# A change to a kernel

A Trainium2 kernel in raw Bass. Each change is traced through the code before it is run; then its result is given, and at the end why.

## The inputs

The reference program's inputs, by name, type and shape:

~~~text
x: float32 [4, 1024, 256]
ctx_768: float32 [4, 77, 192]
mask_BxS2_bk0: bool [4, 77]
L0_xattn_ln_x_g: float32 [192]
L0_xattn_ln_x_b: float32 [192]
L0_xattn_ln_l_g: float32 [256]
L0_xattn_ln_l_b: float32 [256]
L0_xattn_qn_g: float32 [64]
L0_xattn_kn_g: float32 [64]
L0_xattn_Wq: float32 [256, 256]
L0_xattn_Wkv: float32 [512, 192]
L0_xattn_Wlkv: float32 [512, 256]
L0_xattn_Wo: float32 [256, 256]
L0_xattn_bo: float32 [256]
L0_ffn_gate_w: float32 [64, 256]
L0_ffn_gate_bias: float32 [64]
L0_ffn_w_gate: float32 [64, 256, 128]
L0_ffn_w_up: float32 [64, 256, 128]
L0_ffn_w_down: float32 [64, 128, 256]
~~~

## The kernel

This version passes the check below. Parts that the changes do not touch are left out, as marked.

~~~python
from contextlib import ExitStack
import numpy as np
import concourse.bass as bass
from concourse import mybir
F32 = mybir.dt.float32
F32R = mybir.dt.float32r
BF16 = mybir.dt.bfloat16
U32 = mybir.dt.uint32
I32 = mybir.dt.int32
U8 = mybir.dt.uint8
ALU = mybir.AluOpType
ACT = mybir.ActivationFunctionType
AX = mybir.AxisListType
P = 128
B, S, D = 4, 1024, 256
NCTX, DCTX = 77, 192
H, DH = 4, 64
PR = H // 2
TPB = S // P
QT = 4
QW = QT * P
NKT = TPB + 1
NCP = NCTX + 1
NK = S + NCP
VW = DH + 1
VP = 3 * DH
NSC = 3
E, TOPK, G, TG, CAP = 64, 8, 8, 4, 256
EG = E // G
I = 128
ROUTE_SCALE = 2.5
NTOK = B * S
DUMP = CAP
ROW = D + 1 + E
LN_EPS = 1e-5
RMS_EPS = 1e-8
BIG = 1e30
MAGIC = 0x5F3759DF
SIDE = 3
RING = 8
PLANES = 3
JOIN_PARTS = 4
W_FREE = (16, 22, 39)
W_BUFS = W_FREE[-1]
NPR = 3
KEY_PAIRS = (NKT + 1) // 2
NORMED = {(B - 1, 0): ((0, 2), (2, 4)), (B - 1, 1): ((0, 2), (2, 3), (3, 4))}
CHOSEN = {(B - 1, 0): ((0, 2), (2, 4))}
BY_QUERIES = ((B - 1, 1),)
def key_order(b):
    return (0, 1, 2, 3, 4, 5, 6, 7, TPB) if b == 0 else (4, 5, 6, 7, 0, 1, 2, 3, TPB)
COST = {"z": {"act": 0.6}, "ln_turn": {"pe": 0.25, "act": 0.95}, "qk": {"pe": 1.75, "act": 1.2},
        "v": {"pe": 0.9, "act": 0.4, "dve": 0.7}, "rs": {"dve": 0.7}, "norm": {"pool": 1.8}, "norm_q": {"pool": 1.5},
        "hi": {"act": 1.7}, "lo": {"pool": 1.3}, "ql": {"pool": 1.8}, "q_turn": {"pe": 0.45, "act": 0.6},
        "k_turn": {"pe": 0.45, "act": 0.6}, "kv_done": {}, "stats": {"dve": 0.9}, "x_next": {},
        "max": {"pe": 0.45, "dve": 1.4}, "max_ctx": {"pe": 0.95, "dve": 1.0}, "mask_ctx": {"dve": 1.3}, "neg": {"dve": 0.4},
        "qb": {"pe": 0.9, "act": 1.2}, "residual": {"pool": 3.2}, "proj": {"pe": 0.9, "dve": 1.1}, "store": {},
        "hn_scale": {"dve": 0.7}, "hn": {"act": 0.6}, "hn_turn": {"pe": 0.25, "act": 0.4},
        "logits": {"pe": 0.45, "act": 0.25}, "gates": {"dve": 0.9}, "group_sums": {"dve": 2.2}, "groups": {"dve": 0.9},
        "mask_groups": {"dve": 1.4}, "bar_groups": {"dve": 0.45}, "best": {"dve": 0.9},
        "replace": {"dve": 1.2}, "chosen": {"dve": 0.45}, "count": {"dve": 0.8}, "pos": {"pe": 0.6, "dve": 0.9},
        "slots": {"dve": 1.5}, "slot_ids": {"dve": 0.4}, "weights": {"dve": 1.2}, "scale_weights": {"dve": 0.65},
        "scat": {"pool": 1.3}, "scale": {"dve": 2.3}, "lag": {}}
SCORES, VALUES, COPIES = {"pe": 0.95, "act": 1.2}, {"pe": 1.75}, {"act": 2.4}
SLOT = 2.4
STATS_PIECES = 9
CHOICE = ("gates", "group_sums", "groups", "mask_groups", "bar_groups", "best", "replace", "chosen",
          "count", "pos", "slots", "slot_ids", "weights", "scale_weights")
CHOICE_TIME = {"gates": 0.9, "group_sums": 2.2, "groups": 0.85, "mask_groups": 1.4, "bar_groups": 0.45,
               "best": 0.75, "replace": 1.2, "chosen": 0.45, "count": 0.9, "pos": 0.9, "slots": 1.4, "slot_ids": 0.4,
               "weights": 1.2, "scale_weights": 0.65}
ENGINES = ("pe", "act", "dve", "pool", "sp")
UNITS = {"ln_turn": (1, "act"), "qk": (1, "act"), "v": (1, "act"), "q_turn": (1, "act"), "k_turn": (1, "act"),
         "max": (2, "dve"), "max_ctx": (2, "dve"), "qb": (2, "act"), "proj": (1, "dve"), "hn_turn": (1, "act"),
         "logits": (1, "act"), "pos": (1, "dve")}
PATIENCE = 0.3
FILLS = 5
HALF_SCATTERS = 16 * QT * TOPK
PHASE = 2 * NKT * PR
KEY_PACE = 4
ROOM = 1
LAST_MAXIMA = ((0, 12), (17, 29), (33, 50))
LAST_ROUTES = ((0, 0, 37), (0, 2, 43), (1, 0, 56))
ROUTE_PACE = 6
START = -60
class Plan:
    def __init__(self):
        self.tasks, self.steps, self.blocks = [], [], []
        self.slots, self.load, self.at, self.newest, self.last_scatter = {}, {}, {}, {}, 0
        order = [(b, x, pr) for b in range(B) for x in range(2) for pr in range(PR)]
        n_slots = PHASE * 2 * B
        for g in range(n_slots):
            self.fill(g, SCORES if g % 2 == 0 else VALUES)
            if g % (2 * NKT) == 2 * NKT - 1:
                self.fill(g, COPIES)
        self.keys(0, START, START, 3)
        self.maxima((0, 0, 0), START, -3)
        for n, blk in enumerate(order[1:]):
            self.scales(order[n], 2 * NKT * (n + 1))
        self.put(("residual", 0, 0), 0)
        for b in range(B):
            a = 2 * PHASE * b
            for n, blk in enumerate([(b, 0, 1), (b, 1, 0), (b, 1, 1)]):
                first, due = LAST_MAXIMA[n] if b == B - 1 else (2 * NKT * n, 2 * NKT * (n + 1) - 4)
                self.maxima(blk, a + first, a + due)
            if b + 1 < B:
                self.stats(b + 1, a - 10 if b else a)
                self.keys(b + 1, a, a + PHASE, KEY_PACE)
                self.maxima((b + 1, 0, 0), a + PHASE + 2 * NKT, a + 2 * PHASE - 4)
            for x in range(2):
                if (b, x) not in ((0, 0), (B - 1, 1)):
                    self.route((b, 0) if x else (b - 1, 1), a + PHASE * x + 4)
        for x, q, at in LAST_ROUTES:
            rows_made = self.row_tasks(B - 1, x, q, q + 2)
            if q:
                last = rows_made.index(("hn", B - 1, x, QT - 1)) + 1
                rows_made[last:last] = [("store", B - 1, x), ("residual", B - 1, 1)]
            for n, t in enumerate(rows_made + self.choice_tasks(B - 1, x, q, q + 2)):
                self.slots.setdefault(n_slots - 2 * PHASE + at + n // ROUTE_PACE, []).append(t)
        for g in range(START, 0):
# ... lines 121 to 144 left out
    def fill(self, g, cost):
        for e, c in cost.items():
            at = g
            while c > 0:
                have = self.load.get((e, at), 0.0)
                part = min(c, max(SLOT - have, 0.0))
                self.load[(e, at)] = have + part
                c -= part
                at += 1
    def put(self, t, first, after=(), room=ROOM):
        first = max([first, self.newest.get(t[0], first)] + [self.at[k] + hop for k, hop in after])
        cost = COST[t[0]]
        def over(g):
            return max([0.0] + [self.load.get((e, g), 0.0) + c - SLOT for e, c in cost.items()])
        g = min(range(first, first + room + 1), key=over)
        self.slots.setdefault(g, []).append(t)
        for e, c in cost.items():
            self.load[(e, g)] = self.load.get((e, g), 0.0) + c
        self.at[t] = self.newest[t[0]] = g
        return g
    def chain(self, tasks, first, after=(), pace=0):
        for n, t in enumerate(tasks):
            self.put(t, first + int(pace * n), after)
            after = [(t, 0 if n + 1 < len(tasks) and set(COST[tasks[n + 1][0]]) == set(COST[t[0]]) else 1)]
        return after
    def scales(self, blk, first):
        self.chain([("scale", *blk, q) for q in range(2)], first + 1, pace=2)
    def stats(self, b, first):
        self.put(("x_next", b), first, [(("z", b - 1, TPB), 1)])
        self.chain([("stats", b, n) for n in range(STATS_PIECES)], first, [(("x_next", b), 4)])
# ... lines 175 to 207 left out
        after = [(("neg", *self.last_blk), 1)] if first > 0 else []
# ... lines 209 to 215 left out
    def route(self, half, first):
# ... lines 217 to 226 left out
        pace = 1.0 if half < (B - 2, 1) and x else 0.5
        for n in range(QT * TOPK):
            self.last_scatter = first + int(pace * n)
            self.slots.setdefault(self.last_scatter, []).append(("scat", b, x, n // TOPK, n % TOPK))
    def add(self, kind, *args):
        if kind == "scores":
            self.steps.append(args)
            if args[3] == 0:
                self.blocks.append(args[:3])
        self.tasks.append((kind, *args))
    def row_tasks(self, b, x, q0, q1):
        out = [("proj", b, x, t) for t in range(q0, q1)]
        out += [("hn_scale", b, x, n, q0, q1) for n in range(4)]
        out += [("hn", b, x, t) for t in range(q0, q1)]
        for t in range(q0, q1):
            out.append(("hn_turn", b, x, t))
            if t > q0:
                out.append(("logits", b, x, t - 1))
        return out + [("logits", b, x, q1 - 1)]
    def choice_tasks(self, b, x, q0, q1):
        return [(kind, b, x, q0, q1) for kind in CHOICE] + [("scat", b, x, q, k) for q in range(q0, q1)
                                                             for k in range(TOPK)]
    def route_tasks(self, b, x):
        out = [t for tiles in NORMED.get((b, x), ((0, QT),)) for t in self.row_tasks(b, x, *tiles)]
        last = out.index(("hn", b, x, QT - 1))
        out[last + 1:last + 1] = [("store", b, x), ("residual", b, 1) if x == 0 else ("residual", b + 1, 0)]
        for part in CHOSEN.get((b, x), ((0, QT),)):
            out += [(kind, b, x, *part) for kind in CHOICE]
        return out
    def normed_with(self, b, x, q):
        return next(k for k in NORMED.get((b, x), ((0, QT),)) if k[0] <= q < k[1])
    def needs(self, t):
        kind = t[0]
        def made(b, j, each=NKT, of=1):
            return each * b + key_order(b).index(j) // of
        def tile_at(at):
            return at // NKT, key_order(at // NKT)[at % NKT]
        if kind in ("z", "ln_turn", "qk", "v", "q_turn", "k_turn"):
            b, j = t[1:]
            at, pair = made(b, j), made(b, j, KEY_PAIRS, 2)
            two_before = tile_at(at - 2) if at >= 2 else None
            mine = key_order(b).index(j) // 2
        if kind == "z":
# ... lines 270 to 373 left out
        elif kind == "hn":
            b, x, q = t[1:]
            yield "act", 0.42, [("hn_scale", b, x, 3, *self.normed_with(b, x, q), "dve")] + (
                [("scat", b - 1, x, QT - 1, TOPK - 1, "pool", 3.5)] if b else [])
        elif kind == "hn_turn":
            n = self.rank[t]
# ... lines 380 to 386 left out
        elif kind in CHOICE:
# ... lines 388 to 398 left out
            if kind == "slot_ids" and b and not q0:
                done.append(("scat", b - 1, x, QT - 1, TOPK - 1, "pool", 3.5))
            yield "dve", CHOICE_TIME[kind] * (0.36 + 0.16 * (q1 - q0)), done
        elif kind == "scat":
            b, x, q, k = t[1:]
            q0, q1 = self.part_of[(b, x, q)]
            yield "pool", 1.29, [("slot_ids", b, x, q0, q1, "dve"), ("scale_weights", b, x, q0, q1, "dve"),
                                 ("hn", b, x, q, "act")] + (
                                     [("values", *self.steps[self.paced(*t[1:])], "pe")] if self.paced(*t[1:]) else [])
        elif kind == "scores":
            n = self.step_no[t[1:]]
# ... lines 410 to 443 left out
    def behind(self, t, e):
        if t == ("residual", 0, 0) and e == "pool":
            return [("qb", 0, 0, 0, "act")]
        if t == ("stats", 1, 0):
            return [("neg", 0, 0, 0, "dve")]
        if e == "pe" and t[0] == "max" and t[1:4] == (0, 0, 0) and t[5] == 0:
            return [("ln_turn", 0, TPB, "pe")]
        if e == "pe" and t[0] in ("max", "max_ctx") and t[1:4] == (0, 0, 1):
            return [("qb", 0, 0, 0, "pe")]
        return []
    def paced(self, b, x, q, k):
        if (b, x) < (B - 2, 0):
            return NKT * PR * (2 * b + x + 2) + (TOPK * q + k) // 2
    def normed(self, at):
        b, pair = at // KEY_PAIRS, at % KEY_PAIRS
        return ("norm_q" if pair < KEY_PAIRS - 1 else "norm", b, pair, "pool")
    def schedule(self):
# ... lines 461 to 470 left out
        for n, t in enumerate(tasks):
            parts = list(self.needs(t))
            for e, time, done in parts:
                done = done + self.behind(t, e)
                if e == "pe" and t[0] in UNITS:
                    done = done + [(*k, -time) for other, _, need in parts if other == UNITS[t[0]][1] for k in need
                                   if k != (*t, "pe") and type(k[-1]) is str]
                queues[e].setdefault(t[0], []).append((n, t, time, done))
        for e in ENGINES:
# ... lines 480 to 482 left out
        self.order = {e: [] for e in ENGINES}
        banks = [None] * SIDE
        filled = 0
        self.units = []
        def ready(e, n, t, time, done):
            at = free[e]
            for k in done:
                late = 0.06
                if type(k[-1]) is float:
                    k, late = k[:-1], k[-1]
                if k not in end:
                    return None
                at = max(at, end[k] + late)
            if e == "pe" and t[0] in UNITS:
                for i in range(UNITS[t[0]][0]):
                    last = banks[(filled + i) % SIDE]
                    if last:
                        if last not in end:
                            return None
                        at = max(at, end[last] + 0.06)
            return at
        best = {}
        while any(queues[e] for e in ENGINES):
            for e in ENGINES:
                if e in best:
                    continue
                can = [(ready(e, *k[-1]), k[-1]) for k in queues[e].values()]
                can = [k for k in can if k[0] is not None]
                if can:
                    soon = min(k[0] for k in can)
                    best[e] = min((k for k in can if k[0] <= soon + PATIENCE), key=lambda k: k[1][0])
            e = min(best, key=lambda k: best[k][0])
            at, (n, t, time, done) = best[e]
            queues[e][t[0]].pop()
            if not queues[e][t[0]]:
                del queues[e][t[0]]
            free[e] = end[(*t, e)] = at + time
            self.order[e].append(t)
            if e == "pe" and t[0] in UNITS:
                count, by = UNITS[t[0]]
                for i in range(count):
                    banks[filled % SIDE] = (*t, by)
                    filled += 1
                self.units += [t] if count == 1 else [(*t, i) for i in range(count)]
            best = {}
        self.end = end
def build(nc, a, out):
    with ExitStack() as ctx:
        def sem(name):
            return ctx.enter_context(nc.semaphore(name))
        slot_rows = nc.dram_tensor("slot_rows", [E * CAP, ROW], F32).ap()
        sums = [nc.dram_tensor(f"sum{n}", [NTOK + DUMP, D], F32).ap() for n in range(1, PLANES)]
        names = ["x_loaded", "ctx_loaded", "wqkv_in", "wkvx_in", "qk_g_in", "misc_in", "mask_loaded", "mask_made", "ctx_masked",
                 "const_made", "empty_made", "pads_made", "filled", "vec_step", "pool_step", "stats_done", "z_made", "unit_full",
                 "emptied_act", "emptied_vec", "squares_summed", "rs_made", "normed", "hi_made", "lo_made", "ql_made",
                 "kb_copied0", "kb_copied1", "neg_made", "scores_full", "probs_made", "values_done",
                 "o_copied", "o_scaled", "xres_loaded", "xres_based", "x2_stored", "hn_scaled", "hn_made", "sel_made",
                 "slots_made", "rows_made", "scattered0", "scattered1",
                 *[f"w_early{n}" for n in range(3)], *[f"w_loaded{n}" for n in range(W_BUFS)],
                 *[f"x_in{n}" for n in range(RING)], "rows_turned", "turned_copied", "gate_up", "silu_made", "h_made",
                 "y_full", "y_made", *[f"added{n}" for n in range(PLANES)], *[f"sums{n}_in" for n in range(JOIN_PARTS)],
                 *[f"out{n}_in" for n in range(JOIN_PARTS)], "summed", "stored_out"]
        program(nc, a, out, slot_rows, sums, {n: sem(n) for n in names}, ctx)
def rsqrt(v, link, x, shifted, y, t, pieces=range(4)):
    if 0 in pieces:
        link(v.tensor_scalar(shifted, x.bitcast(U32), 1, None, ALU.logical_shift_right))
        link(v.tensor_scalar(y.bitcast(I32), shifted, -1.0, float(MAGIC), ALU.mult, ALU.add))
    for n in pieces:
        if n > 0:
            link(v.scalar_tensor_tensor(t, y, -0.5, y, ALU.mult, ALU.mult))
            link(v.tensor_tensor(t, t, x, ALU.mult))
            link(v.scalar_tensor_tensor(y, t, 1.5, y, ALU.add, ALU.mult))
def layernorm_stats(v, link, s, m, b, piece):
    eps_v, scale, scale2, half, shifted = (m[n] for n in ("st_v", "ln_s", "st_r", "st_t", "st_i"))
    mean, var = m["mv"][:, :, 0], m["mv"][:, :, 1]
    lat = slice(0, TPB)
    if piece < 3:
        if piece == 0:
            v.wait_ge(s["x_loaded"], 16 * (b + 1))
            v.wait_ge(s["ctx_loaded"], 16 * (b + 1))
        for j in range(3 * piece, 3 * piece + 3):
            src = m["xin"][:, j, :] if j < TPB else m["xctx"][:]
            rj = P if j < TPB else NCTX
            i = v.bn_stats(m["bn"][0:rj, j, :], src)
        link(i)
    elif piece == 3:
        for j in range(NKT):
            rj = P if j < TPB else NCTX
            i = v.bn_aggr(m["mv"][0:rj, j, :], m["bn"][0:rj, j, :])
        link(i)
    elif piece == 4:
        link(v.tensor_scalar(eps_v[:], var, LN_EPS, None, ALU.add))
        rsqrt(v, link, eps_v[:], shifted[:], scale[:], half[:], (0, 1))
    elif piece == 5:
        rsqrt(v, link, eps_v[:], shifted[:], scale[:], half[:], (2, 3))
    elif piece == 6:
        link(v.tensor_tensor(eps_v[:, lat], scale[:, lat], scale[:, lat], ALU.mult))
        link(v.tensor_tensor(eps_v[:, lat], eps_v[:, lat], var[:, lat], ALU.mult))
        link(v.tensor_scalar(eps_v[:, lat], eps_v[:, lat], LN_EPS, None, ALU.add))
        rsqrt(v, link, eps_v[:, lat], shifted[:, lat], scale2[:, lat], half[:, lat], (0,))
    elif piece == 7:
# ... lines 584 to 588 left out
def program(nc, a, out, slot_rows, sums, s, ctx):
    def sb(name, shape, dt=F32):
        return ctx.enter_context(nc.sbuf_tensor(name, shape, dt))
    with ExitStack() as first:
        def sb_first(name, shape, dt=F32):
            return first.enter_context(nc.sbuf_tensor(name, shape, dt))
        pool_mem = sb_first("pool", [P, PR * NKT * VP + TPB * D + 4 * 2 * D])
        K = [sb_first("K0", [P, H, NK], F32R), sb_first("K1", [P, H, NK], F32R)]
# ... lines 597 to 629 left out
    V = [pool_mem[:, 0:x_at].rearrange("p (g t d) -> p g t d", g=PR, t=NKT), V1[:]]
# ... lines 631 to 665 left out
    ps_s = ctx.enter_context(nc.psum_tensor("ps_s", [P, NSC, QW], F32))
    ps_o = ctx.enter_context(nc.psum_tensor("ps_o", [P, 2, QW], F32))
    ps_u = ctx.enter_context(nc.psum_tensor("ps_u", [P, SIDE, 512], F32))
    m = locals()
    def parts(t, count, size):
        return [t[:, size * n:size * (n + 1)] for n in range(count)]
# ... lines 672 to 687 left out
    slots_dram = slot_rows.rearrange("(e p t) r -> e p t r", p=P, t=2)
    plan = Plan()
    units, steps, blocks = plan.units, plan.steps, plan.blocks
    unit_no = {u: i for i, u in enumerate(units)}
    step_no = {u: i for i, u in enumerate(steps)}
# ... lines 693 to 695 left out
    pos_units = [u for u in units if u[0] == "pos"]
    scaled_no = {(t[4], *t[1:3]): n for n, t in enumerate(t for t in plan.tasks if t[0] == "hn_scale" and t[3] == 3)}
    part_no = {(*u[1:3], q): n for n, u in enumerate(pos_units) for q in range(u[3], u[4])}
    def owner(u):
        return "vec" if UNITS[u[0]][1] == "dve" else "act"
    emptied = [0] * len(units)
    for e in ("act", "dve"):
        n = 0
        for t in plan.order[e]:
            if t[0] in UNITS and UNITS[t[0]][1] == e:
                for u in [t] if UNITS[t[0]][0] == 1 else [(*t, i) for i in range(2)]:
                    n += 1
                    emptied[unit_no[u]] = n
    def bank(u):
        return ps_u[:, unit_no[u] % SIDE, :]
    def wait_full(eng, u):
        eng.wait_ge(s["unit_full"], unit_no[u] + 1)
    def wait_empty(eng, u):
        eng.wait_ge(s["emptied_" + owner(u)], emptied[unit_no[u]])
    def wait_block(eng, blk):
        eng.wait_ge(s["values_done"], NKT * (block_no[blk] + 1))
    def rows_of(j):
        return P if j < TPB else NCTX
    def queries(b, x):
        return (Q0, QL0) if x == 0 else (Q1[b % 2], QL1[b % 2])
    quarters = st[:].rearrange("p c a (g e) d -> p (c a g) (e d)", e=2).rearrange("p k (f d) -> p k f d", f=4)
    def of_block(b, x, n, k):
        return (k // 2, 2 * n + k % 2) if (b, x) in BY_QUERIES else (n, k)
    def raw_pairs(at):
        return raw[:, at % 2].rearrange("p c a (g e) d -> p (c a g) e d", e=2)
    def made(b, j, each=NKT, of=1):
        return each * b + key_order(b).index(j) // of
    def of_tiles(pair):
        return slice(0, 4 * PR) if pair < KEY_PAIRS - 1 else slice(2 * PR, 3 * PR)
    def ql_count(at):
        return (KEY_PAIRS - 1) * (at // KEY_PAIRS) + min(at % KEY_PAIRS + 1, KEY_PAIRS - 1)
    def keys_of(pair):
        return slice(2 * PR, of_tiles(pair).stop)
    def norms(r, at, pair):
        flat = r[:, at % 2].rearrange("p c a h -> p (c a h)")
        return flat if pair < KEY_PAIRS - 1 else flat[:, 2 * H:3 * H]
# ... lines 737 to 739 left out
    with ExitStack() as inner, nc.Block() as block:
        inner.enter_context(nc.allow_non_contiguous_dma(reason="small constants"))
        @block.sync
        def _(sp):
            def fill_slots(half):
                mine = slice(half * E // 2, (half + 1) * E // 2)
                sp.dma_start(slot_rows.rearrange("(e p t) r -> p e (t r)", p=P, t=2)[:, mine, :],
                             empty.rearrange("p t r -> p (t r)").unsqueeze(1).to_broadcast([P, E // 2, 2 * ROW])
                             ).then_inc(s["filled"], 16)
            def copy_kb(b, pr):
                for h in range(2 * pr, 2 * pr + 2):
                    high = slice(0, DH) if h % 2 == 0 else slice(DH, 2 * DH)
                    sp.dma_start(Kb[0:DH, h, 0:NK].bitcast(F32), K[b % 2][high, h, :].bitcast(F32)
                                 ).then_inc(s[f"kb_copied{pr}"], 16)
# ... lines 754 to 768 left out
            fill_slots(0)
            for t in plan.order["sp"]:
                kind = t[0]
                if kind == "kv_done":
# ... lines 773 to 791 left out
                        copy_kb(b + 1, 1)
                    if b == B - 2:
                        sp.wait_ge(s["z_made"], NKT * B)
                        sp.wait_ge(s["lo_made"], KEY_PAIRS * B)
                        sp.wait_ge(s["ql_made"], (KEY_PAIRS - 1) * B)
                        for e in range(W_FREE[0]):
                            sp.dma_start(w_at[e], a["wexp"][e]).then_inc(s["w_early0"], 16)
                elif kind == "o_copy" and t[1:] == (B - 1, 0, PR - 1):
                    wait_block(sp, t[1:])
                    sp.wait_ge(s["squares_summed"], NKT * B)
                    for e in range(W_FREE[0], W_FREE[1]):
                        sp.dma_start(w_at[e], a["wexp"][e]).then_inc(s["w_early1"], 16)
                elif kind == "store":
                    b, x = t[1:]
                    wait_empty(sp, ("proj", b, x, QT - 1))
                    sp.dma_start(out_dram[b][:, QT * x:QT * x + QT, :], xres[:]).then_inc(s["x2_stored"], 16)
                elif kind == "residual":
                    b, x = t[1:]
                    before = 2 * b + x
                    if before:
                        sp.wait_ge(s["x2_stored"], 16 * before)
                        sp.wait_ge(s["hn_made"], QT * before)
                    sp.dma_start(xres[:], x_dram[b][:, QT * x:QT * x + QT, :]).then_inc(s["xres_loaded"], 16)
                elif kind == "x_next":
                    b = t[1]
                    sp.wait_ge(s["z_made"], NKT * b)
                    sp.dma_start(xin, x_dram[b]).then_inc(s["x_loaded"], 16)
                    sp.dma_start(xctx[:], a["ctx"][b]).then_inc(s["ctx_loaded"], 16)
            wait_block(sp, (B - 1, 1, PR - 1))
            for e in range(W_FREE[1], W_FREE[2]):
                sp.dma_start(w_at[e], a["wexp"][e]).then_inc(s["w_early2"], 16)
            def load_rows(e):
                sp.dma_start(xr[e % RING], slots_dram[e]).then_inc(s[f"x_in{e % RING}"], 16)
            for x in range(2):
                sp.wait_ge(s[f"scattered{x}"], B * HALF_SCATTERS)
            sp.wait_ge(s["x2_stored"], 16 * 2 * B)
            for e in range(RING):
                load_rows(e)
            for e in range(RING, E):
                sp.wait_ge(s["y_made"], e - RING + 1)
                load_rows(e)
                later = e - RING + W_BUFS
                if later < E:
                    sp.dma_start(w_at[later % W_BUFS], a["wexp"][later]).then_inc(s[f"w_loaded{later % W_BUFS}"], 16)
            plane_v = [k[0:NTOK, :].rearrange("(n p t) d -> n p (t d)", p=P, t=NTOK // P // JOIN_PARTS)
                       for k in (out, *sums)]
            for plane in (*range(1, PLANES), 0):
                sp.wait_ge(s[f"added{plane}"], 32 * len(range(plane, E, PLANES)))
                for n in range(JOIN_PARTS):
                    sp.dma_start(sum_at[plane][n], plane_v[plane][n]).then_inc(
                        s[f"sums{n}_in" if plane else f"out{n}_in"], 16)
            for n in range(JOIN_PARTS):
                sp.wait_ge(s["summed"], n + 1)
                sp.dma_start(plane_v[0][n], sum_at[0][n]).then_inc(s["stored_out"], 16)
            sp.wait_ge(s["stored_out"], 16 * JOIN_PARTS)
        @block.gpsimd
        def _(pool):
            n_pool = 0
            def link(ins):
                nonlocal n_pool
                n_pool += 1
                ins.then_inc(s["pool_step"], 1)
                pool.wait_ge(s["pool_step"], n_pool)
            link(pool.memset(ident[:], 0.0))
            pool.affine_select(out=ident[:], in_=ident[:], compare_op=ALU.not_equal, fill=1.0, base=0,
                               pattern=[[-1, P]], channel_multiplier=1).then_inc(s["const_made"], 1)
            pool.memset(rows[1][:], 0.0)
            link(pool.memset(empty, 0.0))
            pool.iota(empty[:, :, D:D + 1], pattern=[[P, 2], [0, 1]], base=NTOK, channel_multiplier=1,
                      allow_small_or_imprecise_dtypes=True).then_inc(s["empty_made"], 1)
            pool.wait_ge(s["empty_made"], 1)
            link(pool.memset(Kb[DH:VW, :, :].bitcast(F32), 1.0))
            link(pool.memset(K[1][:, :, NK - 1:NK].bitcast(F32), 0.0))
            pool.memset(K[0][:, :, NK - 1:NK].bitcast(F32), 0.0).then_inc(s["pads_made"], 1)
            for v_ in V:
                pool.memset(v_[:, :, :, DH:2 * DH], 1.0).then_inc(s["pads_made"], 1)
            link(pool.memset(ones[:], 1.0))
            pool.affine_select(out=tri[:], in_=ones[:], compare_op=ALU.is_gt, fill=0.0, base=0, pattern=[[1, P]],
                               channel_multiplier=-1)
            pool.iota(slot_base[:], pattern=[[CAP, E]], base=1, channel_multiplier=0,
                      allow_small_or_imprecise_dtypes=True)
            pool.iota(token_id[:], pattern=[[P, TPB]], base=0, channel_multiplier=1,
                      allow_small_or_imprecise_dtypes=True).then_inc(s["const_made"], 1)
            def scatter(b, x, q, k):
                n = part_no[(b, x, q)]
                if k == 0:
                    pool.wait_ge(s["slots_made"], n + 1)
                    pool.wait_ge(s["rows_made"], n + 1)
                    pool.wait_ge(s["hn_made"], QT * (2 * b + x) + q + 1)
                    pool.wait_ge(s["filled"], 16 * FILLS)
                if plan.paced(b, x, q, k) and k % 2 == 0:
                    pool.wait_ge(s["values_done"], plan.paced(b, x, q, k) + 1)
                pool.indirect_dma_start(
                    out=slot_rows, out_offset=bass.IndirectOffsetOnAxis(ap=slot_idx[x][:, q, k:k + 1], axis=0),
                    in_=rows[x][:, q, :], in_offset=None, bounds_check=E * CAP - 1,
                    oob_is_err=False).then_inc(s[f"scattered{x}"], 16)
            for t in plan.order["pool"]:
                kind = t[0]
                if kind == "norm":
                    b, pair = t[1:]
                    at = KEY_PAIRS * b + pair
                    rows_ = raw[:, at % 2].rearrange("p c a h d -> p (c a h) d")
                    if pair == KEY_PAIRS - 1:
                        rows_ = rows_[:, 2 * H:3 * H, :]
                    y = norms(rs_y, at, pair)
                    pool.wait_ge(s["rs_made"], at + 1)
                    i = pool.tensor_tensor(rows_, rows_, y.unsqueeze(2).to_broadcast([P, y.shape[1], DH]), ALU.mult)
                    if pair == KEY_PAIRS - 1:
                        i.then_inc(s["normed"], 1)
                    else:
                        link(i)
                elif kind == "norm_q":
                    b, pair = t[1:]
                    at = KEY_PAIRS * b + pair
                    mine = raw[:, at % 2, 0].rearrange("p a h d -> p a (h d)")
                    if at == 0:
                        pool.wait_ge(s["pads_made"], 2)
                    pool.tensor_tensor(mine, mine, gam[:].rearrange("p h d -> p (h d)").unsqueeze(1).to_broadcast(
                        [P, 2, H * DH]), ALU.mult).then_inc(s["normed"], 1)
                elif kind == "lo":
                    b, pair = t[1:]
                    at = KEY_PAIRS * b + pair
                    mine = keys_of(pair)
                    pool.wait_ge(s["hi_made"], at + 1)
                    pool.tensor_tensor(quarters[:, mine, 1:3, :], raw_pairs(at)[:, mine],
                                       quarters[:, mine, 0:4:3, :].bitcast(F32), ALU.subtract
                                       ).then_inc(s["lo_made"], 1)
                elif kind == "ql":
                    b, pair = t[1:]
                    at = KEY_PAIRS * b + pair
# ... lines 922 to 942 left out
            for e in range(E):
# ... lines 944 to 946 left out
                for t in range(2):
                    pool.indirect_dma_start(
                        out=(out, *sums)[e % PLANES],
                        out_offset=bass.IndirectOffsetOnAxis(ap=row_ids[:, e % RING, t:t + 1], axis=0),
                        in_=y_out[e % RING][:, t, :], in_offset=None, bounds_check=NTOK + DUMP - 1, oob_is_err=True,
                        compute_op=ALU.add).then_inc(s[f"added{e % PLANES}"], 16)
        @block.tensor
        def _(pe):
            def free_bank(u):
                if unit_no[u] >= SIDE:
                    wait_empty(pe, units[unit_no[u] - SIDE])
            pe.wait_ge(s["const_made"], 1)
            for t in plan.order["pe"]:
                kind = t[0]
                if t in unit_no:
# ... lines 962 to 1040 left out
                elif kind == "scores":
# ... lines 1042 to 1050 left out
                    for hh in range(2):
# ... lines 1052 to 1055 left out
                        if (b, x) in BY_QUERIES:
                            for e in range(2):
                                h, mine = 2 * hh + e, slice(2 * P * e, 2 * P * (e + 1))
                                pe.matmul(dst[:, mine], K[b % 2][:, h, kt * P:kt * P + rk],
                                          queries(b, x)[0][:, h, 2 * P * pr:2 * P * (pr + 1)], start=(e == 0),
                                          stop=False, skip_group_check=True)
                                i = pe.matmul(dst[:, mine], Kb[:, h, kt * P:kt * P + rk],
                                              qbT[block_no[(b, x, pr)] % 2][:, hh, mine], start=False, stop=(e == 1),
                                              skip_group_check=True)
                            i.then_inc(s["scores_full"], 1)
                            continue
                        pe.matmul(dst, K[b % 2][:, h, kt * P:kt * P + rk], queries(b, x)[0][:, h, :], start=True,
                                  stop=False)
                        pe.matmul(dst, Kb[:, h, kt * P:kt * P + rk], qbT[block_no[(b, x, pr)] % 2][:, hh, :],
                                  start=False, stop=True).then_inc(s["scores_full"], 1)
                elif kind == "values":
                    b, x, pr, kt = t[1:]
# ... lines 1073 to 1117 left out
                elif kind == "pos":
# ... lines 1119 to 1123 left out
                    for tile in range(first, end):
                        dst = bank(t)[:, tile * E:(tile + 1) * E]
                        pe.matmul(dst, tri[:], selb[:, tile, :], start=(tile == first), stop=False,
                                  skip_group_check=True)
                        i = pe.matmul(dst, ones[:], carry[:, tile, :], start=False, stop=(tile == end - 1),
                                      skip_group_check=True)
                    i.then_inc(s["unit_full"], 1)
            def turn(e):
                pe.wait_ge(s[f"x_in{e % RING}"], 16 * (e // RING + 1))
                if e >= 2:
                    pe.wait_ge(s["turned_copied"], e - 1)
                for k in range(2):
                    for t in range(2):
                        i = pe.transpose(ps_x[:, e % 2, k, t * P:(t + 1) * P], xr[e % RING][:, t, k * P:(k + 1) * P],
                                         ident[:])
                i.then_inc(s["rows_turned"], 1)
# ... lines 1140 to 1154 left out
            def down(e):
                pe.wait_ge(s["h_made"], e + 1)
                if e >= 2:
                    pe.wait_ge(s["y_made"], e - 1)
                for t in range(2):
                    i = pe.matmul(ps_y[:, e % 2, t, :], hid[e % 2][:, t * P:(t + 1) * P],
                                  w_at[e % W_BUFS][:, 4 * I:4 * I + D], start=True, stop=True)
                i.then_inc(s["y_full"], 1)
# ... lines 1163 to 1172 left out
        def _(act):
            for t in plan.order["act"]:
# ... lines 1175 to 1224 left out
                elif kind == "hi":
# ... lines 1226 to 1228 left out
                    if at:
                        wait_full(act, ("k_turn", b, key_order(b)[2 * pair - 1]) if pair else ("k_turn", b - 1, TPB))
                        c, before = (b, pair - 1) if pair else (b - 1, KEY_PAIRS - 2)
                        wait_full(act, ("q_turn", c, key_order(c)[2 * before + 1]))
                        act.wait_ge(s["ql_made"], ql_count(at - 1))
                    if pair < KEY_PAIRS - 1:
# ... lines 1235 to 1269 left out
                    for hh in range(2):
                        u = 2 * n + hh
                        act.wait_ge(s["scores_full"], u + 1)
                        if kt < TPB:
                            act.activation(probs[:, n % NPR, hh, :], ps_s[:, u % NSC, :], ACT.Exp
                                           ).then_inc(s["probs_made"], 1)
                        else:
                            act.activation(probs[0:rk, n % NPR, hh, :], ps_s[0:rk, u % NSC, :], ACT.Exp,
                                           bias=mask_bias[:, b:b + 1]).then_inc(s["probs_made"], 1)
                elif kind == "o_copy":
                    b, x, pr = t[1:]
                    n = block_no[t[1:]]
                    wait_block(act, t[1:])
                    if pr == 0 and n:
                        wait_full(act, ("proj", *blocks[n - 1][:2], QT - 1))
                    if n:
                        act.wait_ge(s["o_scaled"], 2 * n)
                    for hh in range(2):
                        mine, other = slice(DH * hh, DH * (hh + 1)), slice(DH * (1 - hh), DH * (2 - hh))
                        if (b, x) in BY_QUERIES:
                            act.activation(oT[mine, :, 2 * P * pr:2 * P * (pr + 1)],
                                           ps_o[mine, hh, :].rearrange("p (g q) -> p g q", g=PR), ACT.Copy)
                        else:
                            act.activation(oT[mine, pr, :], ps_o[mine, hh, :], ACT.Copy)
                        i = act.activation(den[mine, :], ps_o[other, hh, :], ACT.Copy)
                    i.then_inc(s["o_copied"], 1)
                elif kind == "hn":
                    b, x, tile = t[1:]
                    if tile == plan.normed_with(b, x, tile)[0]:
                        act.wait_ge(s["hn_scaled"], scaled_no[plan.normed_with(b, x, tile)[0], b, x] + 1)
                    if tile == 0:
                        if b == 0:
                            act.wait_ge(s["filled"], 16 * FILLS)
                        else:
                            act.wait_ge(s[f"scattered{x}"], HALF_SCATTERS * b)
                    act.activation(rows[x][:, tile, 0:D], xres[:, tile, :], ACT.Identity,
                                   scale=c_y[:, tile:tile + 1], bias=c_nb[:, tile:tile + 1]).then_inc(s["hn_made"], 1)
                elif kind == "hn_turn":
                    n = turn_units.index(t)
                    if n >= 2:
                        wait_full(act, logit_units[n - 2])
                    act.activation(hnT[:, n % 2, :, :], bank(t)[:, 0:2 * P].rearrange("p (c q) -> p c q", c=2),
                                   ACT.Copy).then_inc(s["emptied_act"], 1)
                elif kind == "logits":
                    b, x, tile = t[1:]
                    if tile == 0 and 2 * b + x:
                        act.wait_ge(s["sel_made"], part_no[(b, 0, QT - 1) if x else (b - 1, 1, QT - 1)] + 1)
                    act.activation(th[:, tile, :], bank(t)[:, 0:E], ACT.Tanh, scale=0.5
                                   ).then_inc(s["emptied_act"], 1)
            def copy(e):
                act.wait_ge(s["rows_turned"], e + 1)
                if e >= 2:
                    act.wait_ge(s["gate_up"], e - 1)
                act.activation(xT[e % 2], ps_x[:, e % 2, :, :], ACT.Copy).then_inc(s["turned_copied"], 1)
            def gate_of(e):
                act.wait_ge(s["gate_up"], e + 1)
                if e >= 2:
                    act.wait_ge(s["h_made"], e - 1)
                act.activation(silu[e % 2], ps_g[:, e % 2, 0, :], ACT.Silu).then_inc(s["silu_made"], 1)
            copy(0)
            copy(1)
            gate_of(0)
            for e in range(1, E):
                if e < E - 1:
                    copy(e + 1)
                gate_of(e)
        @block.vector
        def _(v):
            n_vec = 0
            def link(ins):
                nonlocal n_vec
                n_vec += 1
                ins.then_inc(s["vec_step"], 1)
                v.wait_ge(s["vec_step"], n_vec)
# ... lines 1344 to 1355 left out
            link(v.memset(kept[:, :, NCTX:NCP], 0))
            v.tensor_scalar(masked[:], kept[:], 0.0, None, ALU.is_equal).then_inc(s["mask_made"], 1)
            n_part = 0
            for t in plan.order["dve"]:
# ... lines 1360 to 1415 left out
                elif kind == "neg":
# ... lines 1417 to 1420 left out
                    if (b, x) in BY_QUERIES:
                        i = v.tensor_scalar(queries(b, x)[1][:, :, 2 * pr:2 * pr + 2, DH].rearrange(
                            "p (g i) t -> p g i t", i=2), mx[:].rearrange("p i (g t) -> p g i t", g=PR), -1.0, None, ALU.mult)
                    else:
                        i = v.tensor_scalar(queries(b, x)[1][:, 2 * pr:2 * pr + 2, :, DH:VW], mx[:].unsqueeze(3), -1.0,
                                            None, ALU.mult)
                    i.then_inc(s["neg_made"], 1)
                elif kind == "scale":
# ... lines 1429 to 1447 left out
                elif kind == "hn_scale":
                    b, x, piece, q0, q1 = t[1:]
                    mine = slice(q0, q1)
                    if piece == 0:
                        if 2 * b + x and q0 == 0:
                            v.wait_ge(s["hn_made"], QT * (2 * b + x))
                        link(v.tensor_scalar(c_v[:, mine], mvC[:, mine, 1], LN_EPS, None, ALU.add))
                    rsqrt(v, link, c_v[:, mine], c_i[:, mine], c_y[:, mine], c_t[:, mine], (piece,))
                    if piece == 3:
# ... lines 1457 to 1494 left out
                elif kind == "best":
                    for q in range(*t[3:]):
                        i = v.max(v8[:, q, :], sfc[:, q, :])
                    link(i)
                elif kind == "replace":
                    for q in range(*t[3:]):
                        i = v.match_replace(rep[:, q, :], v8[:, q, :], sfc[:, q, :], -3e38)
                    link(i)
                elif kind == "chosen":
                    link(v.tensor_tensor(selb[:, tiles, :], rep_, sfc_, ALU.not_equal))
                elif kind == "count":
                    for q in range(*t[3:]):
                        i = v.tensor_tensor(carry[:, q + 1, :], carry[:, q, :], selb[:, q, :], ALU.add)
                        if q < tiles.stop - 1:
                            link(i)
                    i.then_inc(s["sel_made"], 1)
                elif kind == "pos":
                    if n_part == 1:
                        v.wait_ge(s["const_made"], 2)
                    pos = bank(t).rearrange("p (q e) -> p q e", e=E)[:, tiles, :]
                    link(v.tensor_tensor(key_, pos, slot_base[:].unsqueeze(1).to_broadcast([P, n_tiles, E]), ALU.add))
                    v.scalar_tensor_tensor(rep_, pos, float(CAP), selb[:, tiles, :], ALU.is_lt, ALU.mult
                                           ).then_inc(s["emptied_vec"], 1)
                elif kind == "slots":
                    wait_empty(v, ("pos", *t[1:]))
                    v.wait_ge(s["sel_made"], n_part)
                    if tiles.stop == QT:
                        link(v.tensor_copy(carry[:, 0, :], carry[:, QT, :]))
                    link(v.tensor_tensor(key_, key_, rep_, ALU.mult))
                    for q in range(*t[3:]):
                        i = v.max(k8[:, q, :], key[:, q, :])
                    link(i)
                elif kind == "slot_ids":
                    if b and tiles.start == 0:
                        v.wait_ge(s[f"scattered{x}"], HALF_SCATTERS * b)
                    link(v.tensor_scalar(adj[:, tiles, :], k8[:, tiles, :], 0.0, 1e6, ALU.is_equal, ALU.mult))
                    v.scalar_tensor_tensor(slot_idx[x][:, tiles, :], k8[:, tiles, :], -1.0, adj[:, tiles, :], ALU.add,
                                           ALU.add).then_inc(s["slots_made"], 1)
                elif kind == "weights":
                    link(v.tensor_tensor(wsel_, sc_, selb[:, tiles, :], ALU.mult))
                    link(v.tensor_reduce(wden_, wsel_, AX.X, ALU.add))
                    link(v.tensor_scalar(wden_, wden_, 1e-20, None, ALU.add))
                    link(v.reciprocal(wden_, wden_))
                elif kind == "scale_weights":
                    link(v.scalar_tensor_tensor(rows[x][:, tiles, D + 1:ROW], wsel_, ROUTE_SCALE,
                                                wden_.unsqueeze(2).to_broadcast([P, n_tiles, E]), ALU.mult, ALU.mult))
                    ids = slice(QT * x + tiles.start, QT * x + tiles.stop)
                    v.tensor_copy(rows[x][:, tiles, D:D + 1], token_id[:, ids].unsqueeze(2)).then_inc(s["rows_made"], 1)
                    if x == 1 and tiles.stop == QT:
                        v.wait_ge(s["rows_made"], n_part)
                        link(v.tensor_scalar(token_id[:], token_id[:], float(S), None, ALU.add))
            def hidden(e):
                v.wait_ge(s["silu_made"], e + 1)
                if e >= 2:
                    v.wait_ge(s["y_full"], e - 1)
                v.tensor_tensor(hid[e % 2], silu[e % 2], ps_g[:, e % 2, 1, :], ALU.mult).then_inc(s["h_made"], 1)
            def weigh(e):
                r = e % RING
                v.wait_ge(s["y_full"], e + 1)
                if e >= RING:
                    v.wait_ge(s[f"added{(e - RING) % PLANES}"], 32 * ((e - RING) // PLANES + 1))
                for t in range(2):
                    v.tensor_scalar(y_out[r][:, t, :], ps_y[:, e % 2, t, :], xr[r][:, t, D + 1 + e:D + 2 + e], None, ALU.mult)
                v.tensor_copy(row_ids[:, r, :].unsqueeze(2), xr[r][:, :, D:D + 1]).then_inc(s["y_made"], 1)
            hidden(0)
            for e in range(1, E):
                hidden(e)
                weigh(e - 1)
            weigh(E - 1)
# ... lines 1564 to 1570 left out
def kernel(x, ctx_768, mask_BxS2_bk0, L0_xattn_ln_x_g, L0_xattn_ln_x_b, L0_xattn_ln_l_g, L0_xattn_ln_l_b,
# ... lines 1572 to 1575 left out
    def chunks(wt, rows):
        return wt.reshape(-1, rows, wt.shape[-1]).transpose(1, 0, 2)
# ... lines 1578 to 1598 left out
    }
    nc = bacc.Bacc("TRN2", target_bir_lowering=False, num_devices=1, dynamic_dma_scratch_size=4096)
    arrays, aps = {}, {}
    for name, value in data.items():
        arrays[f"in_{name}"] = np.ascontiguousarray(value)
        aps[name] = nc.dram_tensor(f"in_{name}", value.shape, mybir.dt.from_np(value.dtype),
                                   kind="ExternalInput").ap()
    out = nc.dram_tensor("out_rows", (NTOK + DUMP, D), F32, kind="ExternalOutput").ap()
# ... lines 1607 to 1610 left out
~~~

## The check

Each version is built for the chip and then run in the instruction-level simulator with its race detector on. The run must end, and the outputs must be finite and agree with the reference within bounds. A version can fail by a data race, a semaphore race, a deadlock, NaN or inf, wrong values, a read of memory that it has not written, or a refusal by the build. The simulator fills memory that was never written with NaN and refuses most reads of bytes that still belong to an earlier tile.

## Change 1, to the kernel above

~~~diff
--- before.py
+++ after.py
@@ -881,6 +881,9 @@
                     pool.wait_ge(s["filled"], 16 * FILLS)
                 if plan.paced(b, x, q, k) and k % 2 == 0:
                     pool.wait_ge(s["values_done"], plan.paced(b, x, q, k) + 1)
+                if plan.paced(b, x, q, k) is None and TOPK * q + k >= 2:
+                    before = HALF_SCATTERS * b + 16 * (TOPK * q + k - 1)
+                    pool.wait_ge(s[f"scattered{x}"], before)
                 pool.indirect_dma_start(
                     out=slot_rows, out_offset=bass.IndirectOffsetOnAxis(ap=slot_idx[x][:, q, k:k + 1], axis=0),
                     in_=rows[x][:, q, :], in_offset=None, bounds_check=E * CAP - 1,
~~~

### Trace

1. One hunk, in `scatter` on the gpsimd queue. For unpaced scatters with `TOPK * q + k >= 2` it adds `pool.wait_ge(s[f"scattered{x}"], before)`, where `before = HALF_SCATTERS * b + 16 * (TOPK * q + k - 1)`. It touches only `scattered0` and `scattered1`; no buffer, bank, tag or shape changes.

2. Which scatters take the wait? `paced` returns a number when `(b, x) < (B - 2, 0)`, that is for b = 0 and 1, and otherwise falls through to `None`. Its smallest number is 18 * 2 = 36, so `is None` and the truth test agree. The new wait runs for b = 2 and 3, both halves. With j = 8q + k, that is j = 2..31, 30 waits a half and 120 in all.

3. The numbers. `HALF_SCATTERS` = 16 * 4 * 8 = 512. For b = 2, x = 0, the earlier batches leave 1024 once all have landed. At j = 2 the wait is 1024 + 16 = 1040, with scatters 0 and 1 issued, able to reach 1056. At j = 16 it is 1024 + 240 = 1264, with 16 issued, able to reach 1280. At j = 31 it is 1024 + 480 = 1504, with 31 issued, able to reach 1520. Each wait therefore asks for one whole DMA less than has been issued.

4. Can the wait hang? Scatters of one half are listed in q, k order, and `scattered{x}` is kept per half, so interleaving of halves does not alter a count. In `schedule`, each kind has its own list and one task is taken from it at a time; the sorting lines are left out, but the printed slot filling is in q, k order. The wait then needs only DMAs issued earlier on the same queue. For b = 3 the base is 1536 and all 1536 increments come from b = 0..2, already required by `hn` through `act.wait_ge(s[f"scattered{x}"], HALF_SCATTERS * b)`. No cycle appears.

5. Is the base settled when j = 0 starts? `pool.wait_ge(s["hn_made"], ...)` follows the `hn` of that half, whose tile 0 waited for `HALF_SCATTERS * b`. Batch b - 1 has wholly landed, so the uncertainty is confined to the current batch.

6. Which increments can meet the wait at j = 2? Scatters 0 and 1 are both in flight: nothing lies between them but the `k % 2` test, which is for paced ones only. Each gives `.then_inc(s[f"scattered{x}"], 16)`. The Trainium skill's DMA page says the 16 are separate +1 writes from engines that finish independently, and that two in-flight DMAs sharing one semaphore let a later DMA's early completions fill an earlier one's count. So 1040 may be 16 from scatter 0, or 10 from scatter 0 and 6 from scatter 1.

7. Does being on one queue settle it? The same page orders nothing across the 16 engines and says completion is not FIFO per issuing engine, so issue order is no closure.

8. Do later trips tighten it? At j = 3 the wait is 1056 with scatters 0, 1 and 2 issued, 1072 possible. Since 1040 never proved scatter 0 finished, all three may still be in part outstanding. The ambiguity persists to 1504.

9. How do neighbouring waits count? `hn` and `slot_ids` wait for 512 * b, the sum of everything issued before the next batch can start. The tail waits for `B * HALF_SCATTERS` = 2048, and `filled` for 16 * `FILLS`. `x_in{e % RING}` gives each ring slot its own semaphore, and `sums{n}_in` each join part. Those are full totals of what can be outstanding; the added wait is not. For `added` the pool's own waits are partly left out, so it settles nothing either way.

10. Does the early passage damage data? No buffer is released on it: `rows[x]` and `slot_idx[x]` are still guarded by the full 512 * b waits. Scattered rows go to distinct slots as before. Values and memory order are unaffected; the semaphore itself is what is ambiguous.

11. Weighing: no deadlock, no illegal operand, no new memory access. The certain finding is a wait below the total of unordered DMA increments on one semaphore, first met at b = 2, x = 0, q = 0, k = 2. The forecast is a semaphore race there; the remaining doubt is whether the detector treats same-queue DMA increments as ordered.

Verdict before the run: it fails with a semaphore race (chance of passing: 14 in 100).

### Result

The version failed with a semaphore race.

~~~text
SemaphoreRace: Pool (I-1117) waits for semaphore $142 scattered0 >= 1040, which can be met by Pool (I-1111) (incremented it to 1040) and also by Pool (I-1114) (incremented it to 1056): on hardware the wait may pass after either.
~~~

## Trying a fix

Step 6 found it: the wait for 1040 on `scattered0` can be met by I-1111 (to 1040) or I-1114 (to 1056). The repair must count every scatter issued; doing so only at even `k` still allows two in flight. No other printed wait shows this slip.

~~~diff
--- before.py
+++ after.py
@@ -882,6 +882,6 @@
                 if plan.paced(b, x, q, k) and k % 2 == 0:
                     pool.wait_ge(s["values_done"], plan.paced(b, x, q, k) + 1)
-                if plan.paced(b, x, q, k) is None and TOPK * q + k >= 2:
-                    before = HALF_SCATTERS * b + 16 * (TOPK * q + k - 1)
+                if plan.paced(b, x, q, k) is None and k % 2 == 0 and TOPK * q + k >= 2:
+                    before = HALF_SCATTERS * b + 16 * (TOPK * q + k)
                     pool.wait_ge(s[f"scattered{x}"], before)
                 pool.indirect_dma_start(
~~~

At b = 2, k = 2 the wait becomes 1024 + 32 = 1056, the whole total issued; the next increment follows the wait on the same queue. The last wait of that half, at j = 30, is 1504 with 30 scatters issued. Each wait needs only earlier DMAs, so no cycle appears provided the left-out sorting keeps q, k order. That order is the remaining risk, and it is small. Chance of passing: 93 in 100.

The patched version passed the check.

The passing run, not repeated on a chip, bears out the count at even `k`. The patch cures the race but orders more than needed: scatter 2 now also waits for scatter 1, so overlap remains only within pairs. "must count every scatter issued" holds only per semaphore, and only for scatters whose increments are ordered neither after the wait nor after the increments that it counts. "No other printed wait shows this slip" leans, for `added`, on Pool waits partly left out; the `q`, `k` order was likewise a guess.

## Why change 1 failed

The deciding rule is from the Trainium skill's DMA page: a wait below the total of the DMAs in flight on one semaphore does not say which of them has landed. Before the change, the printed waits on `scattered{x}` asked only for full totals, in multiples of `HALF_SCATTERS`.

On a chip (not run) an early pass would only loosen the pacing: `rows` and `slot_idx` stay guarded by full totals, and the earlier passing kernel had no such wait.

The trace in hindsight. The forecast was right, by the right cause, and step 6 decided it. The numbers of steps 2, 3 and 9 hold when recounted: 36, 120, 1264 of 1280, 1504 of 1520 and 2048. Step 4 rested on left-out sorting lines of `schedule`, and step 6's "nothing lies between them" on a Pool order that is only partly printed; the run of the patched version ended, which agrees with the order that step 4 assumed. The failing result settles the doubt of step 11: the checker does not treat increments of DMAs from one queue as ordered.

To carry over. When a change throttles DMAs by waiting for fewer increments than those already issued on one semaphore, count what is in flight: every increment that the wait does not count must be ordered after the wait or after the increments that it counts. Where that does not hold, as here, use one semaphore per in-flight slot, as the DMA page advises, or make the threshold the full total issued on that semaphore, which a wait before every second DMA can ask for while two still run together.
